# A change to a kernel

A Trainium2 kernel in Tile. Each change is traced through the code before it is run; then its result is given, and at the end why.

## The inputs

From the reference program:

~~~python
kernel_name = 'mk_adj_preln_d2_adj_512_5e125e'
~~~

The reference program's inputs, by name, type and shape:

~~~text
x: float32 [128, 128, 512]
adj: float32 [128, 128, 128]
L0_gnn_W1: float32 [1024, 512]
L0_gnn_b1: float32 [1024]
L0_gnn_gamma: float32 [1024]
L0_gnn_beta: float32 [1024]
L0_gnn_W2: float32 [512, 1024]
L0_gnn_b2: float32 [512]
L1_gnn_W: float32 [512, 1024]
~~~

## The kernel

This version passes the check below.

~~~python
from contextlib import ExitStack
import concourse.bass as bass
import concourse.tile as tile
from concourse import mybir
from concourse._compat import with_exitstack
FP = mybir.dt.float32
FR = mybir.dt.float32r
AF = mybir.ActivationFunctionType
ALU = mybir.AluOpType
AX = mybir.AxisListType
PSUM = bass.MemoryType.PSUM
DRAM = bass.MemoryType.DRAM
EPS_LN = 1e-5
EPS_DEG = 1e-6
TINY = 1.1754943508222875e-38
DOWN = 1.0 - 2.0**-13
ONE_UP = 1.0 + 2.0**-12
@with_exitstack
def gnn_kernel(
    ctx: ExitStack,
    tc: tile.TileContext,
    x: bass.AP,
    adj: bass.AP,
    w1t: bass.AP,
    b1: bass.AP,
    gamma: bass.AP,
    beta: bass.AP,
    w2t: bass.AP,
    b2: bass.AP,
    wt: bass.AP,
    out: bass.AP,
):
    nc = tc.nc
    N, C, D = x.shape
    DH = w1t.shape[1]
    P = 128
    B = 32
    Q = P // B
    KD, KH = D // P, DH // P
    assert C == P and D == 512 and DH == 2 * D
    ADD, SUB, MUL, MAX, AND = ALU.add, ALU.subtract, ALU.mult, ALU.max, ALU.bitwise_and
    copy = nc.scalar.activation
    const = ctx.enter_context(tc.tile_pool(name="const", bufs=1))
    pool = ctx.enter_context(tc.tile_pool(name="pool", bufs=1))
    dram = ctx.enter_context(tc.tile_pool(name="dram", bufs=3, space=DRAM))
    psum = ctx.enter_context(tc.tile_pool(name="psum", bufs=6, space=PSUM))
    def bank(name):
        return psum.tile([P, 512], FP, tag="w", name=name)
    def small_bank(name):
        return psum.tile([P, 512], FP, tag="n", name=name, bufs=2)
    b1_bc = const.tile([P, DH], FP, name="b1_bc")
    b2_bc = const.tile([P, D], FP, name="b2_bc")
    c0 = const.tile([P, D], FP, name="c0")
    gb = const.tile([P, 2, KH], FP, name="gb")
    eps = const.tile([P, 1], FP, name="eps")
    nc.vector.memset(eps, EPS_LN)
    def parts(tag, k, n):
        return {m: const.tile([P, k, n], FP, name=tag + m) for m in "hld"}
    w1, w2, w3 = parts("w1", KD, DH), parts("w2", KH, D), parts("w3", KD, DH)
    RAW = {}
    def raw(key, tag, chunks):
        RAW[key] = t = pool.tile([P, chunks, 512], FP, tag=tag, name="raw")
        return t
    def split_weight(w, key, ks, cols, eng):
        h, l, d = (w[m][:, ks, cols].bitcast(FR) for m in "hld")
        a = RAW.pop(key)
        copy(h, a, AF.Copy, scale=DOWN)
        eng.tensor_tensor(l, a, h, SUB)
        copy(l, l, AF.Copy, scale=4096.0)
        eng.tensor_tensor(d, l, h, SUB)
    HALVES = slice(0, 512), slice(512, 1024)
    PAIRS = tuple(slice(k, k + 2) for k in range(0, KH, 2))
    def load_w1():
        src = w1t.rearrange("(k p) h -> p k h", p=P)
        for half in range(2):
            for i in range(2):
                t = raw((1, half, i), ("r", "t1", "t2", "t3")[2 * half + i], 2)
                nc.scalar.dma_start(out=t, in_=src[:, PAIRS[i], HALVES[half]])
    def split_w1():
        for half in range(2):
            for i in range(2):
                split_weight(w1, (1, half, i), PAIRS[i], HALVES[half],
                             (nc.vector, nc.gpsimd)[half * i])
    W2_TILES = ((0, 2, "t1"), (2, 2, "t2"), (4, 2, "t3"), (6, 1, "h1"), (7, 1, "h2"))
    def load_w2():
        src = w2t.rearrange("(j k a) o -> j a k o", j=Q, a=B)
        for k, n, tag in W2_TILES:
            t = raw((2, k), tag, n)
            for j in range(Q):
                nc.sync.dma_start(out=t[B * j : B * (j + 1)], in_=src[j, :, k : k + n])
    def scale_w2():
        for k, n, _ in W2_TILES:
            for i in range(n):
                t = RAW[2, k][:, i, :]
                copy(t, t, AF.Copy, scale=vector_of(1, k + i))
    def split_w2():
        for k, n, _ in W2_TILES:
            split_weight(w2, (2, k), slice(k, k + n), slice(0, D), nc.vector)
    ROUNDS = tuple(tuple((c // KD, c % KD) for c in range(3 * i, min(3 * i + 3, 2 * KD)))
                   for i in range(3))
    def load_w3(i):
        src = wt.rearrange("(n j k a) o -> n j a k o", n=2, j=Q, a=B)
        for (half, k), tag in zip(ROUNDS[i], ("h1", "h2", "h3")):
            t = raw((3, half, k), tag, 1)
            for j in range(Q):
                nc.sync.dma_start(out=t[B * j : B * (j + 1), 0], in_=src[1 - half, j, :, k])
    def split_w3(i):
        for half, k in ROUNDS[i]:
            split_weight(w3, (3, half, k), slice(k, k + 1), HALVES[half], nc.gpsimd)
    def load_small():
        for dst, src in ((b1_bc, b1), (b2_bc, b2)):
            nc.sync.dma_start(out=dst, in_=src.partition_broadcast(P))
        for j in range(Q):
            for i, v in enumerate((beta, gamma)):
                nc.sync.dma_start(
                    out=gb[B * j : B * (j + 1), i].rearrange("a (l m) -> a l m", m=2),
                    in_=v.rearrange("(l a) (j m) -> j a l m", a=B, j=Q)[j])
    def vector_of(i, k):
        c = 2 * (k % 4) + k // 4
        return gb[:, i, c : c + 1]
    def chunk_of_w2(k):
        return RAW[2, k][:, 0, :] if k > 5 else RAW[2, k - k % 2][:, k % 2, :]
    def beta_row():
        pc = small_bank("pc")
        for k in range(KH):
            nc.tensor.matmul(pc, vector_of(0, k).to_broadcast([P, P]), chunk_of_w2(k),
                             start=(k == 0), stop=(k == KH - 1))
        nc.vector.tensor_copy(c0, pc)
    X, ADJ, ADJB, ANT = {}, {}, {}, {}
    def load_blocks(dst, src):
        for j in range(Q):
            nc.sync.dma_start(
                out=dst[B * j : B * (j + 1)].rearrange("b (i a) -> b i a", a=B),
                in_=src.rearrange("(i b) (j a) -> j b i a", b=B, a=B)[j],
            )
    def load_x(g):
        X[g] = pool.tile([P, D], FP, tag="x", name="x_t", bufs=6)
        nc.sync.dma_start(out=X[g], in_=x[g])
    def load_adj(g):
        ADJ[g] = pool.tile([P, P], FP, tag="adj", name="adj_t")
        nc.sync.dma_start(out=ADJ[g], in_=adj[g])
    def load_adjb(g):
        ADJB[g] = pool.tile([P, P], FP, tag="adjb", name="adjb", bufs=2)
        load_blocks(ADJB[g], adj[g])
    NM, SD, RS = {}, {}, {}
    def centre(key, sums, width):
        NM[key] = nm = pool.tile([P, 1], FP, tag=f"nm{key[0]}", name="nm", bufs=2)
        copy(nm, sums, AF.Copy, scale=-1.0 / width)
    def spread(key, src, junk, width):
        ss = pool.tile([P, 1], FP, tag=f"ss{key[0]}", name="ss", bufs=2)
        copy(junk, src, AF.Square, bias=NM[key], accum_out=ss)
        SD[key] = sd = pool.tile([P, 1], FP, tag=f"sd{key[0]}", name="sd", bufs=2)
        copy(sd, ss, AF.Sqrt, bias=eps, scale=1.0 / width)
    def sums(key, src, junk, width, func=AF.Identity):
        sm = pool.tile([P, 1], FP, tag=f"sm{key[0]}", name="sm", bufs=2)
        copy(junk, src, func, accum_out=sm)
        centre(key, sm, width)
    def scales(g, kind):
        key = kind, g
        RS[key] = rs = pool.tile([P, 2], FP, tag=f"rs{kind}", name="rs", bufs=2)
        nc.vector.reciprocal(rs[:, 0:1], SD.pop(key))
        nc.vector.tensor_tensor(rs[:, 1:2], NM.pop(key), rs[:, 0:1], MUL)
    def normalise(key, dst, src, func):
        rs = RS.pop(key)
        copy(dst, src, func, bias=rs[:, 1:2], scale=rs[:, 0:1])
    SB, HT, S, DN, H0, Z, PZ = ({} for _ in range(7))
    def mean_operator(g):
        a = ADJ.pop(g)
        deg = pool.tile([P, 1], FP, tag="deg", name="deg", bufs=2)
        nc.vector.tensor_reduce(deg, a, AX.X, ADD)
        nc.vector.tensor_scalar(deg, deg, EPS_DEG, None, MAX)
        nc.vector.reciprocal(deg, deg)
        nc.vector.tensor_scalar(a, a, deg, None, MUL)
        ADJ[g] = a
    def mean_out(g):
        ANT[g] = trip_out(ADJ.pop(g), "an")
    def mean_in(g):
        d = ANT[g]
        ANT[g] = pool.tile([P, P], FP, tag="anb", name="anb")
        load_blocks(ANT[g], d)
    def mean_transpose(g):
        anb = ANT[g]
        ANT[g] = pool.tile([P, P], FP, tag="ant", name="ant", bufs=4)
        nc.vector.transpose(ANT[g], anb)
    def incidence(g):
        HT[g] = at = pool.tile([P, P], FP, tag="ht", name="adjt")
        nc.vector.transpose(at, ADJB.pop(g))
        SB[g] = sb = pool.tile([P, P + 1], FP, tag="sb", name="sb")
        nc.vector.tensor_copy(sb[:, P : P + 1], at[:, 0:1])
        nc.vector.tensor_scalar(at, at, 0.0, None, ALU.not_equal)
        cnt = pool.tile([P, 1], FP, tag="cnt", name="cnt", bufs=2)
        nc.vector.tensor_reduce(cnt, at, AX.X, ADD)
        nc.vector.tensor_scalar(cnt, cnt, 1.0, None, MAX)
        nc.vector.reciprocal(cnt, cnt)
        nc.vector.tensor_scalar(sb[:, :P], at, cnt, None, MUL)
    def node_matrix(g):
        ps = small_bank("ps_s")
        nc.tensor.matmul(ps[:, : P + 1], HT.pop(g), SB.pop(g), start=True, stop=True)
        S[g] = pool.tile([P, P], FP, tag="s", name="s", bufs=4)
        copy(S[g], ps[:, :P], AF.Copy)
        inv = pool.tile([P, 1], FP, tag="inv", name="inv", bufs=2)
        w = ps[:, P : P + 1]
        nc.vector.tensor_scalar(inv, w, TINY, None, MAX)
        nc.vector.reciprocal(inv, inv)
        DN[g] = dn = pool.tile([P, 2], FP, tag="dinv", name="dinv", bufs=6)
        nc.vector.scalar_tensor_tensor(dn[:, 0:1], w, 0.0, inv, ALU.is_gt, MUL)
        nc.vector.tensor_scalar(dn[:, 1:2], dn[:, 0:1], ONE_UP, None, MUL)
    def x_sums(g):
        H0[g] = pool.tile([P, D], FP, tag="B", name="h0")
        sums((1, g), X[g], H0[g], D)
        spread((1, g), X[g], H0[g], D)
    def x_norm(g):
        normalise((1, g), H0[g], X[g], AF.Relu)
    def residual(g):
        nc.gpsimd.tensor_tensor(X[g], X[g], H0[g], ADD)
        nc.gpsimd.tensor_tensor(X[g], X[g], b2_bc, ADD)
    def conv1_nodes(g):
        PZ[g] = z = small_bank("pz")
        for k in range(KD):
            nc.tensor.matmul(z[:, k * P : (k + 1) * P], H0[g][:, k * P : (k + 1) * P], S[g],
                             start=True, stop=True)
    def conv1_high(g):
        Z[g] = z = pool.tile([P, 3, KD, P], FP, tag="z", name="z")
        h, l, d = (z[:, i].rearrange("p k c -> p (k c)").bitcast(FR) for i in range(3))
        pz = PZ.pop(g)
        copy(h, pz, AF.Copy, scale=DOWN)
        def low():
            nc.vector.tensor_tensor(l, pz, h, SUB)
        def rest():
            nc.vector.scalar_tensor_tensor(d, h, 2.0**-12, l, MUL, SUB)
        PZ[g] = low, rest
    def conv1_low(g):
        PZ[g][0]()
    def conv1_rest(g):
        PZ.pop(g)[1]()
        z = Z[g].bitcast(FR)
        Z[g] = [lambda k, i=i: z[:, i, k, :] for i in range(3)]
    def product(left, w, kk, cols, main=None, name="p"):
        wr = [w[m].bitcast(FR) for m in "hld"]
        pm, pd = bank(name + "m"), bank(name + "d")
        for i in range(2):
            for k in range(kk):
                nc.tensor.matmul(pm, left[i](k), wr[i][:, k, cols], start=(i == 0 and k == 0),
                                 stop=(i == 1 and k == kk - 1))
        main(pm)
        for k in range(kk):
            nc.tensor.matmul(pd, left[2](k), wr[2][:, k, cols], start=(k == 0),
                             stop=(k == kk - 1), skip_group_check=True)
        return pd
    R, PR, NT, N_LEFT, G, PG, PY, H3, H3T, H_LEFT, GB, PB, OP = ({} for _ in range(13))
    def conv1_weights(g, half):
        if half == 0:
            R[g] = pool.tile([P, DH], FP, tag="r", name="r")
        cols = HALVES[half]
        r, dn = R[g][:, cols], DN[g]
        PR[g, half] = product(Z[g], w1, KD, cols,
                              lambda pm: copy(r, pm, AF.Copy, scale=dn[:, 1:2]), "r")
    def conv1_out(g, half):
        cols = HALVES[half]
        r, dn = R[g][:, cols], DN[g]
        nc.vector.scalar_tensor_tensor(r, PR.pop((g, half)), dn[:, 0:1], r, MUL, ADD)
        nc.gpsimd.tensor_tensor(r, r, b1_bc[:, cols], ADD)
    def inner_sums(g):
        sums((2, g), R[g], R[g], DH, AF.Relu)
        spread((2, g), R[g], pool.tile([P, DH], mybir.dt.bfloat16, tag="hbt", name="junk"), DH)
    def inner_norm(g):
        normalise((2, g), R[g], R[g], AF.Identity)
    def trip_out(src, name):
        d = dram.tile(list(src.shape), FP, tag=name + "d", name=name + "_scratch")
        nc.sync.dma_start(out=d, in_=src)
        return d
    def trip_in(d, tag, name):
        width = d.shape[1]
        t = pool.tile([P, Q, width // P, B], FP, tag=tag, name=name + "b")
        for j in range(Q):
            nc.sync.dma_start(out=t[B * j : B * (j + 1)].rearrange("b i k a -> b i (k a)"),
                              in_=d.rearrange("(i b) (j e) -> j b i e", b=B, j=Q)[j])
        return t
    def turned(t, tag, name):
        nt = pool.tile([P, t.shape[2], P], FP, tag=tag, name=name + "t")
        nc.vector.transpose(nt.rearrange("p k (i b) -> p k i b", b=B),
                            t.rearrange("p i k a -> p k i a"))
        return nt
    def inner_out(g):
        NT[g] = trip_out(R.pop(g), "n")
    def inner_in(g):
        NT[g] = trip_in(NT[g], "t2", "n")
    SPLIT = {}
    def split_high(key, a, tags):
        h, l, d = ([list(a.shape), FP, tag, key[0] + m] for tag, m in zip(tags, "hld"))
        def part(shape, dtype, tag, name):
            return pool.tile(shape, dtype, tag=tag, name=name).bitcast(FR)
        h = part(*h)
        copy(h, a, AF.Copy, scale=DOWN)
        def low():
            SPLIT[key] = part(*l)
            nc.gpsimd.tensor_tensor(SPLIT[key], a, h, SUB)
        def rest():
            low = SPLIT.pop(key)
            t = part(*d)
            nc.vector.scalar_tensor_tensor(t, h, 2.0**-12, low, MUL, SUB)
            return [lambda k, v=v: v[:, k, :] for v in (h, low, t)]
        return low, rest
    def inner_turn(g):
        NT[g] = turned(NT[g], "t1", "n")
    def inner_high(g):
        NT[g] = split_high(("n", g), NT[g], ("t3", "t2", "t1"))
    def inner_low(g):
        NT[g][0]()
    def inner_rest(g):
        N_LEFT[g] = NT.pop(g)[1]()
    def conv2_weights(g):
        G[g] = t = pool.tile([P, D], FP, tag="A", name="g")
        PG[g] = product(N_LEFT.pop(g), w2, KH, slice(0, D),
                        lambda pm: copy(t, pm, AF.Copy, scale=ONE_UP), "g")
    def conv2_weights_out(g):
        nc.vector.tensor_tensor(G[g], PG.pop(g), G[g], ADD)
    def conv2_bias(g):
        nc.gpsimd.tensor_tensor(G[g], G[g], c0, ADD)
    def conv2_nodes(g):
        PY[g] = py = small_bank("py")
        nc.tensor.matmul(py, S.pop(g), G.pop(g), start=True, stop=True)
    def conv2_out(g):
        nc.vector.scalar_tensor_tensor(X[g], PY.pop(g), DN.pop(g)[:, 0:1], X[g], MUL, ADD)
    def layer1_sums(g):
        H3[g] = pool.tile([P, D], FP, tag="A", name="h3")
        sums((3, g), X[g], H3[g], D)
        spread((3, g), X[g], H3[g], D)
    def layer1_norm(g):
        normalise((3, g), H3[g], X[g], AF.Relu)
    def layer1_trip_out(g):
        H3T[g] = trip_out(H3.pop(g), "h")
    def layer1_trip_in(g):
        H3T[g] = trip_in(H3T[g], "hbt", "h")
    def layer1_turn(g):
        H3T[g] = turned(H3T[g], "h1", "h")
    def layer1_high(g):
        H3T[g] = split_high(("h", g), H3T[g], ("h2", "h3", "h1"))
    def layer1_low(g):
        H3T[g][0]()
    def layer1_rest(g):
        H_LEFT[g] = H3T.pop(g)[1]()
    def layer1_mean(g):
        GB[g] = t = pool.tile([P, D], FP, tag="B", name="gb_t")
        PB[g] = product(H_LEFT[g], w3, KD, slice(0, 512),
                        lambda pm: copy(t, pm, AF.Copy, scale=ONE_UP), "b")
    def layer1_mean_out(g):
        nc.vector.tensor_tensor(GB[g], PB.pop(g), GB[g], ADD)
    def layer1_self(g):
        o = pool.tile([P, D], FP, tag="A", name="o")
        OP[g] = o, product(H_LEFT.pop(g), w3, KD, slice(512, 1024),
                           lambda pm: copy(o, pm, AF.Copy, scale=ONE_UP), "a")
    def aggregate(g):
        nc.tensor.matmul(OP[g][1], ANT.pop(g), GB.pop(g), start=False, stop=True,
                         skip_group_check=True)
    def finish(g):
        o, pd = OP.pop(g)
        nc.vector.tensor_tensor(o, pd, o, ADD)
        nc.vector.scalar_tensor_tensor(X[g], o, 0.0, X[g], MAX, ADD)
        nc.sync.dma_start(out=out[g], in_=X.pop(g))
    def step(s):
        def do(f, g, *a):
            if 0 <= g < N:
                f(g, *a)
        do(load_x, s + 2)
        do(load_adjb, s + 3)
        do(load_adj, s)
        do(conv2_bias, s - 2)
        do(residual, s + 1)
        do(layer1_rest, s - 3)
        do(conv1_weights, s, 0)
        do(inner_turn, s - 1)
        do(conv1_out, s, 0)
        do(inner_high, s - 1)
        do(inner_low, s - 1)
        do(conv2_nodes, s - 2)
        do(conv2_out, s - 2)
        do(mean_operator, s)
        do(mean_out, s)
        do(conv1_weights, s, 1)
        do(conv1_out, s, 1)
        do(conv1_nodes, s + 1)
        do(layer1_sums, s - 2)
        do(scales, s - 2, 3)
        do(conv1_high, s + 1)
        do(layer1_norm, s - 2)
        do(layer1_trip_out, s - 2)
        do(mean_in, s)
        do(inner_rest, s - 1)
        do(conv1_low, s + 1)
        do(layer1_mean, s - 3)
        do(layer1_mean_out, s - 3)
        do(conv1_rest, s + 1)
        do(inner_sums, s)
        do(layer1_self, s - 3)
        do(scales, s, 2)
        do(inner_norm, s)
        do(layer1_trip_in, s - 2)
        do(inner_out, s)
        do(aggregate, s - 3)
        do(finish, s - 3)
        do(x_sums, s + 2)
        do(incidence, s + 2)
        do(scales, s + 2, 1)
        do(x_norm, s + 2)
        do(conv2_weights, s - 1)
        do(layer1_turn, s - 2)
        do(layer1_high, s - 2)
        do(layer1_low, s - 2)
        do(mean_transpose, s)
        do(inner_in, s)
        do(conv2_weights_out, s - 1)
        do(node_matrix, s + 2)
    with tc.manual_schedule():
        load_w1()
        load_x(0)
        load_adjb(0)
        load_x(1)
        load_adjb(1)
        load_small()
        for g in range(2):
            incidence(g)
            node_matrix(g)
        x_sums(0)
        scales(0, 1)
        x_norm(0)
        conv1_nodes(0)
        conv1_high(0)
        conv1_low(0)
        conv1_rest(0)
        residual(0)
        x_sums(1)
        scales(1, 1)
        x_norm(1)
        split_w1()
        load_adjb(2)
        load_w2()
        step(0)
        beta_row()
        scale_w2()
        split_w2()
        load_w3(0)
        split_w3(0)
        step(1)
        load_w3(1)
        split_w3(1)
        load_w3(2)
        split_w3(2)
        for s in range(2, N + 3):
            step(s)
_OUT = ((128, 128, 512), "float32")
def kernel(x, adj, L0_gnn_W1, L0_gnn_b1, L0_gnn_gamma, L0_gnn_beta, L0_gnn_W2, L0_gnn_b2, L1_gnn_W):
    import numpy as np
    import concourse.bacc as bacc
    from concourse.bass_utils import run_bass_kernel_spmd
    given = {
        "x": np.asarray(x),
        "adj": np.asarray(adj),
        "w1t": np.asarray(L0_gnn_W1).T,
        "b1": np.asarray(L0_gnn_b1),
        "gamma": np.asarray(L0_gnn_gamma).reshape(-1, 128).T,
        "beta": np.asarray(L0_gnn_beta).reshape(-1, 128).T,
        "w2t": np.asarray(L0_gnn_W2).T,
        "b2": np.asarray(L0_gnn_b2),
        "wt": np.asarray(L1_gnn_W).T,
    }
    nc = bacc.Bacc("TRN2", target_bir_lowering=False, num_devices=1)
    arrays, args = {}, []
    for name, a in given.items():
        a = np.ascontiguousarray(a)
        arrays[f"in_{name}_dram"] = a
        args.append(nc.dram_tensor(f"in_{name}_dram", a.shape, mybir.dt.from_np(a.dtype), kind="ExternalInput").ap())
    shape, dtype = _OUT
    args.append(nc.dram_tensor("out_dram", shape, mybir.dt.from_np(np.dtype(dtype)), kind="ExternalOutput").ap())
    with tile.TileContext(nc) as tc:
        gnn_kernel(tc, *args)
    r = run_bass_kernel_spmd(nc, [arrays], core_ids=[0])
    return r.results[0]["out_dram"]
~~~

## The check

Each version is built for the chip and then run in the instruction-level simulator with its race detector on. The run must end, and the outputs must be finite and agree with the reference within bounds. A version can fail by a data race, a semaphore race, a deadlock, NaN or inf, wrong values, a read of memory that it has not written, or a refusal by the build. The simulator fills memory that was never written with NaN and refuses most reads of bytes that still belong to an earlier tile. Tile gives a tile its slot at its first write; tiles of one tag take their slots in the order in which the code first writes them, while other ready work may be reordered; a deadlock over slots is found when the kernel is built.

## Change 1, to the kernel above

~~~diff
--- before.py
+++ after.py
@@ -40,6 +40,7 @@
     assert C == P and D == 512 and DH == 2 * D
     ADD, SUB, MUL, MAX, AND = ALU.add, ALU.subtract, ALU.mult, ALU.max, ALU.bitwise_and
     copy = nc.scalar.activation
+    HALVES = slice(0, 512), slice(512, 1024)
     const = ctx.enter_context(tc.tile_pool(name="const", bufs=1))
     pool = ctx.enter_context(tc.tile_pool(name="pool", bufs=1))
     dram = ctx.enter_context(tc.tile_pool(name="dram", bufs=3, space=DRAM))
@@ -54,82 +55,76 @@
     gb = const.tile([P, 2, KH], FP, name="gb")
     eps = const.tile([P, 1], FP, name="eps")
     nc.vector.memset(eps, EPS_LN)
-    def parts(tag, k, n):
-        return {m: const.tile([P, k, n], FP, name=tag + m) for m in "hld"}
-    w1, w2, w3 = parts("w1", KD, DH), parts("w2", KH, D), parts("w3", KD, DH)
+    def parts(tag):
+        return {m: const.tile([P, KH, 512], FP, name=tag + m) for m in "hld"}
+    w1, w2, w3 = parts("w1"), parts("w2"), parts("w3")
     RAW = {}
-    def raw(key, tag, chunks):
-        RAW[key] = t = pool.tile([P, chunks, 512], FP, tag=tag, name="raw")
-        return t
-    def split_weight(w, key, ks, cols, eng):
-        h, l, d = (w[m][:, ks, cols].bitcast(FR) for m in "hld")
-        a = RAW.pop(key)
-        copy(h, a, AF.Copy, scale=DOWN)
-        eng.tensor_tensor(l, a, h, SUB)
-        copy(l, l, AF.Copy, scale=4096.0)
-        eng.tensor_tensor(d, l, h, SUB)
-    HALVES = slice(0, 512), slice(512, 1024)
-    PAIRS = tuple(slice(k, k + 2) for k in range(0, KH, 2))
-    def load_w1():
+    class Chunks:
+        def __init__(self, w, k, n, tag):
+            self.raw = pool.tile([P, n, 512], FP, tag=tag, name="raw")
+            self.h, self.l, self.d = (w[m][:, k : k + n].bitcast(FR) for m in "hld")
+        def high(self):
+            copy(self.h, self.raw, AF.Copy, scale=DOWN)
+        def low(self, eng):
+            eng.tensor_tensor(self.l, self.raw, self.h, SUB)
+        def scale(self, eng=nc.scalar):
+            if eng is nc.scalar:
+                copy(self.l, self.l, AF.Copy, scale=4096.0)
+            else:
+                eng.tensor_scalar(self.l, self.l, 4096.0, None, MUL)
+        def rest(self, eng):
+            eng.tensor_tensor(self.d, self.l, self.h, SUB)
+        def split(self, eng):
+            self.high()
+            self.low(eng)
+            self.scale(nc.vector)
+            self.rest(eng)
+    def load_w1(half, i, queue):
         src = w1t.rearrange("(k p) h -> p k h", p=P)
-        for half in range(2):
-            for i in range(2):
-                t = raw((1, half, i), ("r", "t1", "t2", "t3")[2 * half + i], 2)
-                nc.scalar.dma_start(out=t, in_=src[:, PAIRS[i], HALVES[half]])
-    def split_w1():
-        for half in range(2):
-            for i in range(2):
-                split_weight(w1, (1, half, i), PAIRS[i], HALVES[half],
-                             (nc.vector, nc.gpsimd)[half * i])
-    W2_TILES = ((0, 2, "t1"), (2, 2, "t2"), (4, 2, "t3"), (6, 1, "h1"), (7, 1, "h2"))
-    def load_w2():
-        src = w2t.rearrange("(j k a) o -> j a k o", j=Q, a=B)
-        for k, n, tag in W2_TILES:
-            t = raw((2, k), tag, n)
-            for j in range(Q):
-                nc.sync.dma_start(out=t[B * j : B * (j + 1)], in_=src[j, :, k : k + n])
-    def scale_w2():
-        for k, n, _ in W2_TILES:
-            for i in range(n):
-                t = RAW[2, k][:, i, :]
-                copy(t, t, AF.Copy, scale=vector_of(1, k + i))
-    def split_w2():
-        for k, n, _ in W2_TILES:
-            split_weight(w2, (2, k), slice(k, k + n), slice(0, D), nc.vector)
-    ROUNDS = tuple(tuple((c // KD, c % KD) for c in range(3 * i, min(3 * i + 3, 2 * KD)))
-                   for i in range(3))
-    def load_w3(i):
+        c = RAW[1, half, i] = Chunks(w1, KD * half + 2 * i, 2, ("r", "t1", "t2", "t3")[2 * half + i])
+        queue.dma_start(out=c.raw, in_=src[:, 2 * i : 2 * i + 2, HALVES[half]])
+    W2_TILES = {6: (1, "h1"), 7: (1, "h2"), 0: (1, "h3"), 1: (1, "A"), 2: (2, "t1"), 4: (2, "t2")}
+    def load_w2(k):
+        n, tag = W2_TILES[k]
+        c = RAW[2, k] = Chunks(w2, k, n, tag)
+        for j in range(Q):
+            nc.sync.dma_start(
+                out=c.raw[B * j : B * (j + 1)],
+                in_=w2t.rearrange("(j k a) o -> j a k o", j=Q, a=B)[j, :, k : k + n])
+    def scale_w2(k):
+        for i in range(W2_TILES[k][0]):
+            t = RAW[2, k].raw[:, i, :]
+            nc.vector.tensor_scalar(t, t, vector_of(1, k + i), None, MUL)
+    def load_w3(c, tag):
         src = wt.rearrange("(n j k a) o -> n j a k o", n=2, j=Q, a=B)
-        for (half, k), tag in zip(ROUNDS[i], ("h1", "h2", "h3")):
-            t = raw((3, half, k), tag, 1)
-            for j in range(Q):
-                nc.sync.dma_start(out=t[B * j : B * (j + 1), 0], in_=src[1 - half, j, :, k])
-    def split_w3(i):
-        for half, k in ROUNDS[i]:
-            split_weight(w3, (3, half, k), slice(k, k + 1), HALVES[half], nc.gpsimd)
-    def load_small():
-        for dst, src in ((b1_bc, b1), (b2_bc, b2)):
-            nc.sync.dma_start(out=dst, in_=src.partition_broadcast(P))
+        RAW[3, c] = r = Chunks(w3, c, 1, tag)
+        for j in range(Q):
+            nc.sync.dma_start(out=r.raw[B * j : B * (j + 1), 0], in_=src[1 - c // KD, j, :, c % KD])
+    def load_bias(dst, src):
+        nc.sync.dma_start(out=dst, in_=src.partition_broadcast(P))
+    def load_affine():
         for j in range(Q):
             for i, v in enumerate((beta, gamma)):
-                nc.sync.dma_start(
+                nc.gpsimd.dma_start(
                     out=gb[B * j : B * (j + 1), i].rearrange("a (l m) -> a l m", m=2),
                     in_=v.rearrange("(l a) (j m) -> j a l m", a=B, j=Q)[j])
     def vector_of(i, k):
         c = 2 * (k % 4) + k // 4
         return gb[:, i, c : c + 1]
-    def chunk_of_w2(k):
-        return RAW[2, k][:, 0, :] if k > 5 else RAW[2, k - k % 2][:, k % 2, :]
-    def beta_row():
-        pc = small_bank("pc")
-        for k in range(KH):
-            nc.tensor.matmul(pc, vector_of(0, k).to_broadcast([P, P]), chunk_of_w2(k),
-                             start=(k == 0), stop=(k == KH - 1))
-        nc.vector.tensor_copy(c0, pc)
+    BETA = {}
+    def beta_row(k):
+        if not BETA:
+            BETA[0] = small_bank("pc")
+        n = W2_TILES[k][0]
+        for i in range(n):
+            nc.tensor.matmul(BETA[0], vector_of(0, k + i).to_broadcast([P, P]), RAW[2, k].raw[:, i, :],
+                             start=(k + i == 6), stop=(k + i == 5))
+    def beta_out():
+        nc.vector.tensor_copy(c0, BETA[0])
     X, ADJ, ADJB, ANT = {}, {}, {}, {}
-    def load_blocks(dst, src):
+    def load_blocks(dst, src, queue=nc.sync):
         for j in range(Q):
-            nc.sync.dma_start(
+            queue.dma_start(
                 out=dst[B * j : B * (j + 1)].rearrange("b (i a) -> b i a", a=B),
                 in_=src.rearrange("(i b) (j a) -> j b i a", b=B, a=B)[j],
             )
@@ -139,9 +134,9 @@
     def load_adj(g):
         ADJ[g] = pool.tile([P, P], FP, tag="adj", name="adj_t")
         nc.sync.dma_start(out=ADJ[g], in_=adj[g])
-    def load_adjb(g):
+    def load_adjb(g, queue=nc.sync):
         ADJB[g] = pool.tile([P, P], FP, tag="adjb", name="adjb", bufs=2)
-        load_blocks(ADJB[g], adj[g])
+        load_blocks(ADJB[g], adj[g], queue)
     NM, SD, RS = {}, {}, {}
     def centre(key, sums, width):
         NM[key] = nm = pool.tile([P, 1], FP, tag=f"nm{key[0]}", name="nm", bufs=2)
@@ -211,9 +206,9 @@
         spread((1, g), X[g], H0[g], D)
     def x_norm(g):
         normalise((1, g), H0[g], X[g], AF.Relu)
-    def residual(g):
-        nc.gpsimd.tensor_tensor(X[g], X[g], H0[g], ADD)
-        nc.gpsimd.tensor_tensor(X[g], X[g], b2_bc, ADD)
+    def residual(g, eng=nc.gpsimd):
+        eng.tensor_tensor(X[g], X[g], H0[g], ADD)
+        eng.tensor_tensor(X[g], X[g], b2_bc, ADD)
     def conv1_nodes(g):
         PZ[g] = z = small_bank("pz")
         for k in range(KD):
@@ -235,16 +230,18 @@
         PZ.pop(g)[1]()
         z = Z[g].bitcast(FR)
         Z[g] = [lambda k, i=i: z[:, i, k, :] for i in range(3)]
-    def product(left, w, kk, cols, main=None, name="p"):
+    def product(left, w, k0, kk, main, name, between=None):
         wr = [w[m].bitcast(FR) for m in "hld"]
         pm, pd = bank(name + "m"), bank(name + "d")
         for i in range(2):
             for k in range(kk):
-                nc.tensor.matmul(pm, left[i](k), wr[i][:, k, cols], start=(i == 0 and k == 0),
+                nc.tensor.matmul(pm, left[i](k), wr[i][:, k0 + k, :], start=(i == 0 and k == 0),
                                  stop=(i == 1 and k == kk - 1))
         main(pm)
+        if between:
+            between()
         for k in range(kk):
-            nc.tensor.matmul(pd, left[2](k), wr[2][:, k, cols], start=(k == 0),
+            nc.tensor.matmul(pd, left[2](k), wr[2][:, k0 + k, :], start=(k == 0),
                              stop=(k == kk - 1), skip_group_check=True)
         return pd
     R, PR, NT, N_LEFT, G, PG, PY, H3, H3T, H_LEFT, GB, PB, OP = ({} for _ in range(13))
@@ -253,7 +250,7 @@
             R[g] = pool.tile([P, DH], FP, tag="r", name="r")
         cols = HALVES[half]
         r, dn = R[g][:, cols], DN[g]
-        PR[g, half] = product(Z[g], w1, KD, cols,
+        PR[g, half] = product(Z[g], w1, KD * half, KD,
                               lambda pm: copy(r, pm, AF.Copy, scale=dn[:, 1:2]), "r")
     def conv1_out(g, half):
         cols = HALVES[half]
@@ -309,10 +306,11 @@
         NT[g][0]()
     def inner_rest(g):
         N_LEFT[g] = NT.pop(g)[1]()
-    def conv2_weights(g):
+    def conv2_weights(g, between):
+        PG[g] = product(N_LEFT.pop(g), w2, 0, KH, lambda pm: PY.update({g: pm}), "g", between)
+    def conv2_main(g):
         G[g] = t = pool.tile([P, D], FP, tag="A", name="g")
-        PG[g] = product(N_LEFT.pop(g), w2, KH, slice(0, D),
-                        lambda pm: copy(t, pm, AF.Copy, scale=ONE_UP), "g")
+        copy(t, PY.pop(g), AF.Copy, scale=ONE_UP)
     def conv2_weights_out(g):
         nc.vector.tensor_tensor(G[g], PG.pop(g), G[g], ADD)
     def conv2_bias(g):
@@ -342,14 +340,16 @@
         H_LEFT[g] = H3T.pop(g)[1]()
     def layer1_mean(g):
         GB[g] = t = pool.tile([P, D], FP, tag="B", name="gb_t")
-        PB[g] = product(H_LEFT[g], w3, KD, slice(0, 512),
+        PB[g] = product(H_LEFT[g], w3, 0, KD,
                         lambda pm: copy(t, pm, AF.Copy, scale=ONE_UP), "b")
     def layer1_mean_out(g):
         nc.vector.tensor_tensor(GB[g], PB.pop(g), GB[g], ADD)
     def layer1_self(g):
+        OP[g] = product(H_LEFT.pop(g), w3, KD, KD, lambda pm: PB.update({g: pm}), "a")
+    def layer1_self_main(g):
         o = pool.tile([P, D], FP, tag="A", name="o")
-        OP[g] = o, product(H_LEFT.pop(g), w3, KD, slice(512, 1024),
-                           lambda pm: copy(o, pm, AF.Copy, scale=ONE_UP), "a")
+        copy(o, PB.pop(g), AF.Copy, scale=ONE_UP)
+        OP[g] = o, OP[g]
     def aggregate(g):
         nc.tensor.matmul(OP[g][1], ANT.pop(g), GB.pop(g), start=False, stop=True,
                          skip_group_check=True)
@@ -358,95 +358,208 @@
         nc.vector.tensor_tensor(o, pd, o, ADD)
         nc.vector.scalar_tensor_tensor(X[g], o, 0.0, X[g], MAX, ADD)
         nc.sync.dma_start(out=out[g], in_=X.pop(g))
-    def step(s):
+    def step(s, extra={}):
         def do(f, g, *a):
             if 0 <= g < N:
                 f(g, *a)
-        do(load_x, s + 2)
-        do(load_adjb, s + 3)
-        do(load_adj, s)
+            for x in extra.get(f.__name__ + "".join(map(str, a)), ()):
+                x()
+        def between():
+            do(aggregate, s - 3)
+        do(layer1_low, s - 3)
         do(conv2_bias, s - 2)
+        do(conv1_weights, s, 0)
+        do(conv1_out, s, 0)
+        do(layer1_rest, s - 3)
         do(residual, s + 1)
-        do(layer1_rest, s - 3)
-        do(conv1_weights, s, 0)
-        do(inner_turn, s - 1)
-        do(conv1_out, s, 0)
-        do(inner_high, s - 1)
-        do(inner_low, s - 1)
-        do(conv2_nodes, s - 2)
-        do(conv2_out, s - 2)
         do(mean_operator, s)
         do(mean_out, s)
         do(conv1_weights, s, 1)
         do(conv1_out, s, 1)
+        do(conv2_nodes, s - 2)
+        do(conv2_out, s - 2)
+        do(inner_turn, s - 1)
         do(conv1_nodes, s + 1)
         do(layer1_sums, s - 2)
+        do(inner_high, s - 1)
+        do(inner_low, s - 1)
         do(scales, s - 2, 3)
+        do(mean_in, s)
         do(conv1_high, s + 1)
+        do(layer1_mean, s - 3)
         do(layer1_norm, s - 2)
         do(layer1_trip_out, s - 2)
-        do(mean_in, s)
+        do(conv1_low, s + 1)
+        do(conv1_rest, s + 1)
+        do(layer1_mean_out, s - 3)
+        do(layer1_self, s - 3)
+        do(inner_sums, s)
         do(inner_rest, s - 1)
-        do(conv1_low, s + 1)
-        do(layer1_mean, s - 3)
-        do(layer1_mean_out, s - 3)
-        do(conv1_rest, s + 1)
-        do(inner_sums, s)
-        do(layer1_self, s - 3)
+        do(layer1_trip_in, s - 2)
+        do(layer1_self_main, s - 3)
         do(scales, s, 2)
+        do(incidence, s + 2)
         do(inner_norm, s)
-        do(layer1_trip_in, s - 2)
         do(inner_out, s)
-        do(aggregate, s - 3)
+        if 0 <= s - 1 < N:
+            conv2_weights(s - 1, between)
+        else:
+            between()
         do(finish, s - 3)
+        do(load_adjb, s + 4)
+        do(load_adj, s + 1)
+        do(inner_in, s)
+        do(load_x, s + 3)
         do(x_sums, s + 2)
-        do(incidence, s + 2)
+        do(layer1_turn, s - 2)
         do(scales, s + 2, 1)
+        do(conv2_main, s - 1)
         do(x_norm, s + 2)
-        do(conv2_weights, s - 1)
-        do(layer1_turn, s - 2)
+        do(conv2_weights_out, s - 1)
         do(layer1_high, s - 2)
-        do(layer1_low, s - 2)
         do(mean_transpose, s)
-        do(inner_in, s)
-        do(conv2_weights_out, s - 1)
         do(node_matrix, s + 2)
-    with tc.manual_schedule():
-        load_w1()
+    def head():
+        copy(eps_root, eps, AF.Sqrt)
         load_x(0)
-        load_adjb(0)
+        load_adjb(0, nc.scalar)
+        for half in range(2):
+            for i in range(2):
+                load_w1(half, i, nc.sync)
+        load_affine()
+        load_bias(b1_bc, b1)
+        load_adjb(1)
         load_x(1)
-        load_adjb(1)
-        load_small()
-        for g in range(2):
-            incidence(g)
-            node_matrix(g)
+        load_bias(b2_bc, b2)
+        for k in (6, 7, 0, 1):
+            load_w2(k)
+        load_adj(0)
         x_sums(0)
+        incidence(0)
         scales(0, 1)
+        RAW[1, 0, 0].high()
         x_norm(0)
+        node_matrix(0)
+        RAW[1, 0, 1].high()
+        RAW[1, 0, 0].low(nc.vector)
+        RAW[1, 0, 1].low(nc.gpsimd)
         conv1_nodes(0)
+        RAW[1, 0, 0].scale()
         conv1_high(0)
+        RAW[1, 0, 1].scale()
         conv1_low(0)
         conv1_rest(0)
-        residual(0)
+        RAW[1, 0, 0].rest(nc.vector)
+        RAW[1, 0, 1].rest(nc.gpsimd)
+        RAW[1, 1, 0].high()
+        RAW[1, 1, 1].high()
+        RAW[1, 1, 0].low(nc.vector)
+        RAW[1, 1, 1].low(nc.gpsimd)
+        RAW[1, 1, 0].scale()
+        conv1_weights(0, 0)
+        RAW[1, 1, 1].scale()
+        RAW[1, 1, 0].rest(nc.vector)
+        RAW[1, 1, 1].rest(nc.gpsimd)
+        residual(0, nc.vector)
+        conv1_out(0, 0)
+        load_x(2)
+        load_w2(2)
+        load_w2(4)
+        incidence(1)
         x_sums(1)
+        conv1_weights(0, 1)
+        node_matrix(1)
         scales(1, 1)
         x_norm(1)
-        split_w1()
+        conv1_out(0, 1)
         load_adjb(2)
-        load_w2()
-        step(0)
-        beta_row()
-        scale_w2()
-        split_w2()
-        load_w3(0)
-        split_w3(0)
-        step(1)
-        load_w3(1)
-        split_w3(1)
-        load_w3(2)
-        split_w3(2)
-        for s in range(2, N + 3):
+        load_adjb(3)
+        incidence(2)
+        for k in (6, 7, 0, 1):
+            beta_row(k)
+        conv1_nodes(1)
+        conv1_high(1)
+        for k in (2, 4):
+            beta_row(k)
+        for k in (6, 7, 0, 1):
+            scale_w2(k)
+        inner_sums(0)
+        conv1_low(1)
+        conv1_rest(1)
+        residual(1, nc.vector)
+        scales(0, 2)
+        inner_norm(0)
+        inner_out(0)
+        for k in (2, 4):
+            scale_w2(k)
+        beta_out()
+        node_matrix(2)
+        for k in W2_TILES:
+            RAW[2, k].high()
+            RAW[2, k].low(nc.vector)
+            RAW[2, k].scale(nc.vector)
+            if k != 4:
+                RAW[2, k].rest(nc.gpsimd)
+        mean_operator(0)
+        inner_in(0)
+        mean_out(0)
+        load_x(3)
+        load_adjb(4)
+        conv1_weights(1, 0)
+        conv1_out(1, 0)
+        x_sums(2)
+        conv1_weights(1, 1)
+        scales(2, 1)
+        x_norm(2)
+        conv1_out(1, 1)
+        inner_turn(0)
+        inner_high(0)
+        inner_low(0)
+        conv1_nodes(2)
+        conv1_high(2)
+        RAW[2, 4].rest(nc.vector)
+        inner_rest(0)
+        conv2_weights(0, lambda: None)
+        inner_sums(1)
+        conv1_low(2)
+        conv1_rest(2)
+        incidence(3)
+        node_matrix(3)
+        scales(1, 2)
+        inner_norm(1)
+        inner_out(1)
+        load_adj(1)
+        mean_in(0)
+        for c, tag in zip(range(3), ("h1", "h2", "h3")):
+            load_w3(c, tag)
+        residual(2)
+        conv2_main(0)
+        conv2_weights_out(0)
+        mean_operator(1)
+        mean_out(1)
+        x_sums(3)
+        scales(3, 1)
+        x_norm(3)
+        inner_in(1)
+        mean_in(1)
+        load_adj(2)
+        load_x(4)
+        load_adjb(5)
+        mean_transpose(0)
+        mean_transpose(1)
+    eps_root = const.tile([P, 1], FP, name="eps_root")
+    with tc.manual_schedule():
+        def load(*cs):
+            return [lambda c=c, t=t: load_w3(c, t) for c, t in zip(cs, ("h1", "h2", "h3"))]
+        def split(*cs):
+            return [lambda c=c: RAW[3, c].split(nc.vector) for c in cs]
+        head()
+        step(2, {
+            "conv1_out0": split(0, 1, 2) + load(3, 4, 5),
+            "inner_low": split(3, 4, 5) + load(6, 7),
+            "inner_rest": split(6, 7),
+        })
+        for s in range(3, N + 3):
             step(s)
 _OUT = ((128, 128, 512), "float32")
 def kernel(x, adj, L0_gnn_W1, L0_gnn_b1, L0_gnn_gamma, L0_gnn_beta, L0_gnn_W2, L0_gnn_b2, L1_gnn_W):
~~~

### Trace

1. The diff, in order.
- `HALVES` moves up. `parts` makes all nine weight tiles `[P, 8, 512]`.
- `Chunks` replaces `raw`/`split_weight`. Raw tags are r, t1, t2, t3 (w1), h1, h2, h3, A, t1, t2 (w2) and h1..h3 (w3).
- `scale` and `scale_w2` may run on VectorE. `load_affine` uses the gpsimd queue and `load_adjb(0)` the scalar queue.
- `beta_row(k)` is spread out over one bank of tag "n". `residual` takes an engine.
- `product` takes `k0` and `between`. `conv2_main` and `layer1_self_main` hold the main bank (tag "w") longer.
- `step` is reordered and takes `extra`, with loads one group earlier. `head` replaces the prologue and steps 0 and 1. `eps_root` is new.

2. Weight indices. w1 chunk `KD * half + 2 * i` gives 0, 2, 4, 6, each two wide. `conv1_weights` passes `KD * half`, so half 1 reads 4..7, which hold columns 512..1023. w2 keys 6, 7, 0, 1, 2(2), 4(2) cover 0..7. w3 chunk c reads `src[1 - c // KD, j, :, c % KD]`: chunks 0..3 come from source half 1 and serve `layer1_mean` at k0=0, while 4..7 serve `layer1_self` at k0=KD. This is the old mapping with a new layout, so the values agree.

3. Split arithmetic: h = raw·DOWN, l = raw−h, l·4096, d = l−h, in that order for every chunk. In the w2 loop `rest` is skipped for k=4 and issued as `RAW[2, 4].rest(nc.vector)` before `conv2_weights(0, ...)`. For w1, half 1 finishes before `conv1_weights(0, 1)`. `tensor_scalar` on SBUF fp32-width data is legal on VectorE, and the pointer scalar from `gb` has the same start quadrant as its input.

4. Beta row. `start=(k + i == 6)` falls on the first call and `stop=(k + i == 5)` on the last, in order 6,7,0,1,2,3,4,5. Does an interleaved matmul clear the bank's bits? `conv1_nodes(1)` uses the other "n" bank. The Trainium skill on PSUM confines `first_mm` clearing to the bank written, so the sum survives. All raw reads precede `scale_w2`, for 6,7,0,1 as well as for 2 and 4. `beta_out` precedes `conv2_bias(0)` in step 2.

5. Tag "n", two slots. The head order is ps_s0, pz0, ps_s1, pc, pz1, ps_s2, pz2, ps_s3. pc lives until `beta_out`. pz1 needs the slot of ps_s1 or pz0, both finished. ps_s2 is written after `conv1_low(1)` and `beta_out`. pz2 ends at `conv1_low(2)`, before ps_s3. In a step, py ends at `conv2_out`, pz at `conv1_low`, and ps_s comes last. Never more than two are live.

6. Tag "w", six slots. The longest holds are am until `layer1_self_main`, ad until `finish`, gm until `conv2_main`, and gd until `conv2_weights_out`. At most four of these coexist, and both r pairs and the b pair are drained earlier. The aggregate between gm and gd writes ad with `start=False`. Its bits were set by `product`'s own pd matmuls, and gm's start clears only its own bank. `OP[g]` is already the pair `(o, pd)` by then, since `layer1_self_main` runs before `conv2_weights`. `PY[g]` is popped by `conv2_main` in step g+1 and reused by `conv2_nodes` in step g+2.

7. Raw tags in the head.
- r: w1(0,0) is last read by its `low`, then R[0] is written. R[0] ends at `inner_out(0)`, before `conv1_weights(1, 0)`.
- t1 and t2: the w1 raws end at their `low` calls, before `load_w2(2)` and `load_w2(4)`. Those end in the w2 loop, before `inner_in(0)` (t2) and `inner_turn(0)` (t1). `inner_in(1)` comes after `conv2_weights(0)`.
- h1..h3: w2 raws 6, 7, 0 end before `load_w3(0..2)`.
- A: w2 raw 1 ends before `conv2_main(0)`.

8. Step 2 extras. `f.__name__` plus the arguments gives "conv1_out0", "inner_low" and "inner_rest", all matching calls that exist. Splits 0,1,2 precede loads 3,4,5 into h1..h3; splits 3,4,5 precede loads 6,7; split 6,7 precedes `layer1_turn(0)` on h1. The loop name `x` in `do` is local to `do`, so `load_x` still sees the input. w3 is first read in step 3.

9. Rotating inputs. X: the head loads 0..4, step 2 loads 5, and step 3 loads 6 after `finish(0)`, so six slots suffice. adjb, two slots: loads 2 and 3 follow incidences 0 and 1, 4 follows incidence(2), 5 follows incidence(3), 6 follows incidence(4). adj: `load_adj(1)` follows `mean_out(0)`, `load_adj(2)` follows `mean_out(1)`, and step s loads s+1 after `mean_out(s)`. S, four slots: 0..3 in the head, S[0] released by `conv2_nodes(0)` before `node_matrix(4)`.

10. Tag "anb" has one slot. The head writes `mean_in(0)`, then `mean_in(1)`, and only later `mean_transpose(0)`, `mean_transpose(1)`. Is that a slot deadlock? The write of anb1 on the sync queue needs VectorE's transpose of anb0. Before that transpose VectorE has `conv2_weights_out(0)` and, fed by X[3] and adj 1, both loaded earlier on sync, `mean_operator(1)`, `mean_out(1)`'s source work and `scales(3, 1)`. The transpose itself needs only `mean_in(0)` and a free ant slot (four). After `mean_in(1)` the sync queue holds `load_adj(2)`, `load_x(4)`, `load_adjb(5)`, none needed by that transpose. The per-queue graph has no cycle.

11. Could a strict global program order make step 10 fatal? The starting kernel decides it. Its `load_w2` puts w2 chunks 2..3 in t2, `step(0)` ends with `inner_in(0)`, whose `trip_in(NT[g], "t2", "n")` writes t2, and `beta_row`, `scale_w2` and `split_w2` read the old t2 tile after that. It builds with bufs=1, so a blocked sync write lets later work on other engines release the slot. The anb pattern has the same form, and step 10 shows its own lack of a cycle.

12. B, z and hbt. H0[g] ends at `residual(g)` before the next `x_sums` in the head; in steps GB ends at `aggregate(s-3)`, inside `conv2_weights`, before `x_sums(s+2)`. z: `conv1_high(s+1)` follows `conv1_weights(s, 1)`. hbt: the junk tile of `inner_sums` precedes `layer1_trip_in`, which is read by `layer1_turn` in the same step. h3: `layer1_low(s-3)` follows the previous group's products. A in a step: G, H3, o, G, each ended before the next.

13. Space in bytes per partition. Const: 147456 weights + 8192 + 64 + 32 + 32 (eps_root) = 155776. Pool: x 12288, r 4096, t 12288, h 6144, A+B 4096, z 6144, hbt 2048, adj 512, adjb 1024, anb 512, ant 2048, ht 512, sb 544, s 2048, small tiles 1344, total 55648. The sum is 211424 against about 212992. It fits, growing by 32.

14. Tail. For s = 129 and 130, `s - 1` is at least N, so the else branch calls `between()` and aggregates 126 and 127. At s = 128 `conv2_weights(127)` runs. `layer1_low`, `layer1_rest` and `finish` for 127 run in step 130, the last.

15. Head completeness for step 2. Groups 0 and 1 have conv1, inner, the trip in and the mean transpose; group 0 has `conv2_weights_out`; group 2 has z and its residual; group 3 has S and x_norm. Each is what step 2 or a later step uses. `eps_root` is bound before `head()` is called and never read.

16. Weighing. No index, bit or slot fault was found. The riskiest new access is `mean_in(1)` into the single anb slot before `mean_transpose(0)`, closed by the acyclic queues and by the starting kernel's own t2 overlap. The forecast is a pass, with residual doubt on the builder's handling of that slot.

Verdict before the run: it passes the check (chance of passing: 85 in 100).

### Result

The version passed the check.

## Why change 1 passed

A near version deadlocked:

~~~text
DeadlockException: Deadlock detected!
Tile ps_s_311 (needed by I-312, InstMatmult from kernel.py::193) is waiting for a slot of tag 'n' of pool 'psum' (bufs=2); all of that tag's slots are held by pc_299, pz_304.
If the tiles on a line above must be live at the same time, raise bufs= for their tag or give some of them another tag.
  line 588, in kernel: with tile.TileContext(nc) as tc:
~~~

From that version to this one:

~~~diff
--- before.py
+++ after.py
@@ -480,5 +480,4 @@
         conv1_nodes(1)
         conv1_high(1)
-        node_matrix(2)
         for k in (2, 4):
             beta_row(k)
@@ -495,4 +494,5 @@
             scale_w2(k)
         beta_out()
+        node_matrix(2)
         for k in W2_TILES:
             RAW[2, k].high()
~~~

The tightest place is tag "n", with two PSUM slots. The head holds `pc` from the first `beta_row(k)` to `beta_out()`, while `pz` of group 1 is held from `conv1_nodes(1)` to `conv1_low(1)`. This version calls `node_matrix(2)` only after `beta_out()`, so both holders have had their last reads before `ps_s` asks for a slot.

The near version called it right after `conv1_high(1)`. Its message says `ps_s_311` waits for a slot of tag 'n' and that `pc_299` and `pz_304` hold both. Neither could be released:
- `pc` still needed `beta_row(2)` and `beta_row(4)`, which are TensorE matmuls behind the blocked one, and then `beta_out()`.
- `pz` needed `conv1_low(1)`, a VectorE read behind `node_matrix(2)`'s own VectorE instructions, which read `ps`.

The holders and the waiter come from the message. That each engine keeps code order here is the likely reading of `tc.manual_schedule()`. The rule that decides is that a tile needs a slot at its first write, so where the engines keep code order and all of the tag's slots are held, releases that are all queued behind that write, or behind work that reads the new tile, never come.

On a chip. No chip run of this version is shown, and a pass in the simulator leaves that open.

The trace in hindsight. The forecast was right. Step 5 decided it: "ps_s2 is written after `conv1_low(1)` and `beta_out`", with at most two tiles of tag "n" live. It does not trace which queues would block otherwise. Step 16 ranks the anb slot as the riskiest access, while the near run failed at tag "n".

Step 11 is false in "`step(0)` ends with `inner_in(0)`": in the starting kernel `do(node_matrix, s + 2)` follows it and runs for group 2. Its overlap on t2 still stands.

The byte totals of step 13 recount to 155776, 55648 and 211424. The result settles step 10's doubt about `mean_in(1)` before `mean_transpose(0)`: the build accepts it.

To carry over. When a call that opens a tile of a two-slot PSUM tag is moved, list that tag's live tiles at the new place and, if they hold both slots, check that the last read of at least one of them is not queued, on any engine, behind the new tile's instructions.
